# A change to a kernel

A Trainium2 kernel in raw Bass for eight cores. Each change is traced through the code before it is run; then its result is given, and at the end why.

## The inputs

From the reference program:

~~~python
kernel_name = 'mk_seq_preln_d1_jaxref_1024_35d2e1'
def setup_inputs(seed: int = 0):
    np.random.seed(seed)
    _w = jnp.asarray
    def _L0_attn_setup():
        import jax, jax.numpy as jnp
        import numpy as np
        EMBED = 1024
        N_HEAD = 16
        HEAD_DIM = EMBED // N_HEAD
        key = jax.random.key(seed)
        ks = jax.random.split(key, 9)
        def xavier(k, shape, fan_in, fan_out):
            bound = float(np.sqrt(6.0 / (fan_in + fan_out)))
            return jax.random.uniform(k, shape, jnp.float32, -bound, bound)
        x = jax.random.normal(ks[0], (4, 2048, EMBED), jnp.float32)
        wq = xavier(ks[1], (N_HEAD, EMBED, HEAD_DIM), EMBED, HEAD_DIM)
        wk = xavier(ks[2], (N_HEAD, EMBED, HEAD_DIM), EMBED, HEAD_DIM)
        wv = xavier(ks[3], (N_HEAD, EMBED, HEAD_DIM), EMBED, HEAD_DIM)
        bq = jnp.zeros((N_HEAD, 1, HEAD_DIM), jnp.float32)
        bk = jnp.zeros((N_HEAD, 1, HEAD_DIM), jnp.float32)
        bv = jnp.zeros((N_HEAD, 1, HEAD_DIM), jnp.float32)
        bnd = 1.0 / float(np.sqrt(EMBED))
        wo = jax.random.uniform(ks[4], (EMBED, EMBED), jnp.float32, -bnd, bnd)
        bo = jax.random.uniform(ks[5], (EMBED,), jnp.float32, -bnd, bnd)
        return {'x': x, 'wq': wq, 'bq': bq, 'wk': wk, 'bk': bk, 'wv': wv, 'bv': bv, 'wo': wo, 'bo': bo}
    _L0_attn_in = _L0_attn_setup()
    def _L0_ffn_setup():
        import jax, jax.numpy as jnp
        import numpy as np
        D_IN, D_HID = (1024, 4096)
        def _ternary(key, shape):
            return jax.random.randint(key, shape, -1, 2).astype(jnp.float32)
        def _tlin(x, w, s):
            return jnp.einsum('bsi,oi->bso', x, w) * s
        key = jax.random.key(seed)
        ks = jax.random.split(key, 12)
        inv = lambda fan: 1.0 / np.sqrt(fan).astype(np.float32)
        return {'x': jax.random.normal(ks[0], (4, 2048, D_IN), dtype=jnp.float32), 'w1_w': _ternary(ks[1], (D_HID, D_IN)), 'w1_s': jax.random.uniform(ks[2], (D_HID,), dtype=jnp.float32) * inv(D_IN), 'w2_w': _ternary(ks[3], (D_HID, D_IN)), 'w2_s': jax.random.uniform(ks[4], (D_HID,), dtype=jnp.float32) * inv(D_IN), 'h1_w': _ternary(ks[5], (D_HID, D_HID)), 'h1_s': jax.random.uniform(ks[6], (D_HID,), dtype=jnp.float32) * inv(D_HID), 'h2_w': _ternary(ks[7], (D_HID, D_HID)), 'h2_s': jax.random.uniform(ks[8], (D_HID,), dtype=jnp.float32) * inv(D_HID), 'w3_w': _ternary(ks[9], (D_IN, D_HID)), 'w3_s': jax.random.uniform(ks[10], (D_IN,), dtype=jnp.float32) * inv(D_HID)}
    _L0_ffn_in = _L0_ffn_setup()
    _d = {
        "L0_attn_x": _L0_attn_in["x"],
        "L0_attn_wq": _L0_attn_in["wq"],
        "L0_attn_bq": _L0_attn_in["bq"],
        "L0_attn_wk": _L0_attn_in["wk"],
        "L0_attn_bk": _L0_attn_in["bk"],
        "L0_attn_wv": _L0_attn_in["wv"],
        "L0_attn_bv": _L0_attn_in["bv"],
        "L0_attn_wo": _L0_attn_in["wo"],
        "L0_attn_bo": _L0_attn_in["bo"],
        "L0_ffn_w1_w": _L0_ffn_in["w1_w"],
        "L0_ffn_w1_s": _L0_ffn_in["w1_s"],
        "L0_ffn_w2_w": _L0_ffn_in["w2_w"],
        "L0_ffn_w2_s": _L0_ffn_in["w2_s"],
        "L0_ffn_h1_w": _L0_ffn_in["h1_w"],
        "L0_ffn_h1_s": _L0_ffn_in["h1_s"],
        "L0_ffn_h2_w": _L0_ffn_in["h2_w"],
        "L0_ffn_h2_s": _L0_ffn_in["h2_s"],
        "L0_ffn_w3_w": _L0_ffn_in["w3_w"],
        "L0_ffn_w3_s": _L0_ffn_in["w3_s"],
    }
    _x0 = _d["L0_attn_x"]
    _d["L0_attn_x"] = jax.random.normal(jax.random.fold_in(jax.random.key(seed), 1), (8, 2048, 1024), dtype=_x0.dtype)
    del _x0
    return _d
~~~

## The kernel

This version passes the check below. Parts that the changes do not touch are left out, as marked.

~~~python
import itertools
import numpy as np
from contextlib import ExitStack
import concourse.bass as bass
import concourse.mybir as mybir
from concourse.bass_utils import run_bass_kernel_spmd
F32 = mybir.dt.float32
BF16 = mybir.dt.bfloat16
AF = mybir.ActivationFunctionType
ALU = mybir.AluOpType
AX = mybir.AxisListType
B, S, D, H, E, HID = 8, 2048, 1024, 16, 64, 4096
KD = D // 128
KH = HID // 128
NPAIR = H // 2
TC = S // 128
QS = float(8.0 ** -0.5)
LN_EPS = 1e-5
THALF = S // 2
ARENA_SIZE = 211968
NBOTH = 4
UNITS = ([(j, h) for j in range(NBOTH) for h in range(2)] + [(j, 0) for j in range(NBOTH, 8)]
         + [(j, 1) for j in range(NBOTH, 8)])
BLOCKS = [(j, 2 * h + b) for j, h in UNITS for b in range(2)]
NB = len(BLOCKS)
NS = NB * TC
NPB = 8
KSTEP = 48
OSTART = 32 * (8 + NBOTH) + 12
VLAG = 4
VRUN = 4
TURN = 0.27
def side_items():
    out = []
    def window(a, b, *part):
        out.extend((x, a, b) for x in part)
    for j in range(1, 8):
        both = j <= NBOTH
        window(KSTEP * (j - 1), KSTEP * j - 4,
               *([("q", j - 1, 1)] if both else []), ("k", j, 0),
               *([("nq", j - 1, 1)] if both else []), ("k", j, 1), ("nk", j, 0), ("q", j, 0),
               ("nk", j, 1), *([("v", 2 * j - 2), ("v", 2 * j - 1)] if j <= 4 else []), ("nq", j, 0))
    window(7 * KSTEP, OSTART - 10, ("q", NBOTH, 1))
    for j in range(NBOTH, 7):
        window(7 * KSTEP, OSTART - 10, ("q", j + 1, 1), ("nq", j, 1))
    window(7 * KSTEP, OSTART - 10, ("nq", 7, 1))
    window(OSTART, OSTART + 70, *[("o", m) for m in range(KD)], ("l", 0), ("l", 1))
    return out
def rounds_of(item):
    return 1 if item[0] in ("nk", "nq") else KD
GROUPS = tuple((a, a + 2) for a in range(0, TC, 2))
LANDS = (7, 9, 11, 13, 16, 18.5, 21, 23, 25.5, 28, 33, 36, 38.5, 41, 43.5, 46, 37)
def input_order():
    jobs, users, left, came = {}, {}, {}, {}
    def job(name, eng, us, after, prio, lag):
        jobs[name] = (eng, us, prio, lag)
        left[name] = len(after)
        came[name] = 0.0
        for a in after:
            users.setdefault(a, []).append(name)
    for c in range(TC):
        g = [i for i, (a, b) in enumerate(GROUPS) if a <= c < b][0]
        job(("x", c), "in", 0.0, [], 0, 0.0)
        job(("bn", c), "DVE", 1.6, [("x", c)], (2, c), 0.1)
        job(("nz", c), "ACT", 1.19, [("nw", g)] + ([("tr", c - 4)] if c >= 4 else []), (1, c), 0.1)
        job(("tr", c), "PE", 0.55, [("nz", c)] + ([("kt", c - 2)] if c >= 2 else []), (0, c), 0.2)
        job(("kt", c), "ACT", 0.97, [("tr", c)], (1, c), 0.1)
        job(("v", c), "PE", 1.74, [("kt", c), ("wv", 0)] + ([("kv", c - 2)] if c >= 2 else []), (3, c), 0.2)
        job(("kv", c), "DVE", 0.7, [("v", c)], (3, c), 0.1)
    job(("wv", 0), "in", 0.0, [], 0, 0.0)
    for g, (a, b) in enumerate(GROUPS):
        job(("ve", g), "DVE", 0.2, [("bn", b - 1)], (1, g), 0.1)
        job(("rw", g), "ACT", 0.5, [("ve", g)], (0, g), 0.1)
        job(("nw", g), "DVE", 1.35, [("rw", g)], (0, g), 0.1)
    for x, (w, blk) in enumerate((("k", 0), ("q", 0), ("k", 1), ("q", 1), ("k", 2), ("k", 3))):
        after = [("kt", 4 * blk + 3)] + ([("kq", x - 1 if x == 5 else x - 2)] if x >= 2 else [])
        job(("qk", x), "PE", 1.74, after, (2 if x < 5 else 0, x), 0.2)
        job(("kq", x), "ACT", 0.7, [("qk", x)], (2 if x < 5 else 0, x), 0.1)
    for x, need in enumerate((("kq", 3), ("kq", 3), ("kq", 5))):
        job(("sq", x), "DVE", 0.75, [need] + ([("nm", 0)] if x == 2 else []), (2, 20 + x) if x < 2 else (0, 20), 0.1)
        job(("nm", x), "PE", 0.43, [("sq", x)] + ([("fm", x - 1)] if x else [("kq", 4)]), (1, x), 0.2)
        job(("fm", x), "DVE", 1.5, [("nm", x)], (2, 30 + x) if x < 2 else (0, 30), 0.1)
    soon = [(LANDS[n[1]] if n[0] == "x" else LANDS[TC] if n[0] == "wv" else 0.0, n) for n in jobs if not left[n]]
    ready = {"PE": [], "ACT": [], "DVE": []}
    busy = dict.fromkeys(ready, 0.0)
    order = {e: [] for e in ready}
    begun = {}
    now = 0.0
    nextc = {}
    while ("fm", 2) not in begun:
        for t, n in sorted(y for y in soon if y[0] <= now + 1e-9):
            soon.remove((t, n))
            if jobs[n][0] == "in":
                for u in users[n]:
                    left[u] -= 1
                    if not left[u]:
                        soon.append((now, u))
                continue
            ready[jobs[n][0]].append(n)
        if any(t <= now + 1e-9 for t, n in soon):
            continue
        for e in ready:
            can = [n for n in ready[e] if n[1] == nextc.get(n[0], 0)]
            if can and busy[e] <= now + 1e-9:
                n = min(can, key=lambda y: (jobs[y][2], y))
                ready[e].remove(n)
                nextc[n[0]] = n[1] + 1
                order[e].append(n)
                begun[n] = now
                busy[e] = now + jobs[n][1]
                for u in users.get(n, []):
                    left[u] -= 1
                    came[u] = max(came[u], busy[e] + jobs[n][3])
                    if not left[u]:
                        soon.append((came[u], u))
        later = [t for t, n in soon if t > now + 1e-9] + [b for b in busy.values() if b > now + 1e-9]
        now = min(later)
    values = [c for c in range(TC) if ("v", c) not in begun]
    evictions = [c for c in range(TC) if ("kv", c) not in begun and c not in values]
    return order, values, evictions
def pe_pick(ready, rank, val, now):
    best = None
    for n in ready:
        if n[0] == "S":
            return n
        if n[0] == "V":
            turn = n[2] != val["way"]
            if n[1] != val["next"][n[2]] or (turn and now < val["end"] + TURN - 1e-9):
                continue
            ahead = val["next"][n[2]] - val["next"][1 - n[2]]
            key = (rank[n][1] + (0.5 if turn else 0) + (50 if ahead >= VRUN else 0), 1, n[1])
        else:
            key = (rank[n][1], 0, 0)
        if best is None or key < best[0]:
            best = (key, n)
    return best[1] if best else None
def timetable(side, norms, late_values):
# ... lines 138 to 140 left out
    def job(name, eng, us, after, prio, lag=None):
        after = [a for a in after if a is not None]
        eng_of[name], took[name], left[name], rank[name] = eng, us, len(after), prio
        late[name] = {"PE": 0.27, "ACT": 0.08, "DVE": 0.1, "SP": 2.3}[eng] if lag is None else lag
        users.setdefault(name, [])
        for a in after:
            users.setdefault(a, []).append(name)
# ... lines 148 to 151 left out
        I, c = divmod(it, TC)
        j, qb = BLOCKS[I]
        h = qb // 2
        after = [("E", it - 2) if it >= 2 else None]
# ... lines 156 to 158 left out
        after = [("S", it)] + ([("V", it - NPB, 0), ("V", it - NPB, 1)] if it >= NPB else [])
# ... lines 160 to 162 left out
        after = [("E", it)] + ([("C", I - 1)] if c == 0 and I else [])
# ... lines 164 to 178 left out
    for x, (item, a, b) in enumerate(side):
# ... lines 180 to 188 left out
        for r in range(2 * nr):
# ... lines 190 to 192 left out
            if kind == "o" and r == 0:
                after += [("D", 2 * (8 + NBOTH) - 1)]
            job(("R", x, r), "PE", 0.216, after, (1, a + (b - a) * (want + r + 3) / total[a]))
        last = [("R", x, 2 * nr - 1)]
# ... lines 197 to 226 left out
    while n_left:
# ... lines 228 to 268 left out
        if ready["PE"] and busy["PE"] <= now + 1e-9:
            later.append(max(val["end"] + TURN, now + 0.02))
        if later:
            now = min(later)
# ... lines 273 to 275 left out
def build_nc():
    nc = bass.Bass("TRN2", target_bir_lowering=False)
    xst = nc.dram_tensor("xst", [128, KD * S], F32, kind="ExternalInput").ap()
    xtm_d = nc.dram_tensor("xtm", [TC, 128, D], F32, kind="ExternalInput").ap()
    wq_d = nc.dram_tensor("wq", [128, 8192], F32, kind="ExternalInput").ap()
    wk_d = nc.dram_tensor("wk", [128, 8192], F32, kind="ExternalInput").ap()
    wv_d = nc.dram_tensor("wv", [128, 8192], F32, kind="ExternalInput").ap()
    wo_d = nc.dram_tensor("wo", [128, 8192], F32, kind="ExternalInput").ap()
    bq_d = nc.dram_tensor("bq", [128, 8], F32, kind="ExternalInput").ap()
    bk_d = nc.dram_tensor("bk", [128, 8], F32, kind="ExternalInput").ap()
    bv_d = nc.dram_tensor("bvr", [128, D], F32, kind="ExternalInput").ap()
    bo_d = nc.dram_tensor("bo", [128, 8], F32, kind="ExternalInput").ap()
    w1_d = nc.dram_tensor("w1", [KH, 128, KD * 128], F32, kind="ExternalInput").ap()
    w2_d = nc.dram_tensor("w2", [KH, 128, KD * 128], F32, kind="ExternalInput").ap()
    h1_d = nc.dram_tensor("h1", [KH, 128, KH * 128], F32, kind="ExternalInput").ap()
    h2_d = nc.dram_tensor("h2", [KH, 128, KH * 128], F32, kind="ExternalInput").ap()
    w3_d = nc.dram_tensor("w3", [KD, 128, KH * 128], F32, kind="ExternalInput").ap()
    s1_d = nc.dram_tensor("s1", [128, KH], F32, kind="ExternalInput").ap()
    s2_d = nc.dram_tensor("s2", [128, KH], F32, kind="ExternalInput").ap()
    sh1_d = nc.dram_tensor("sh1", [128, KH], F32, kind="ExternalInput").ap()
    sh2_d = nc.dram_tensor("sh2", [128, KH], F32, kind="ExternalInput").ap()
    s3_d = nc.dram_tensor("s3", [128, KD], F32, kind="ExternalInput").ap()
    out_fm = nc.dram_tensor("out_fm", [128, KD * S], F32, kind="ExternalOutput").ap()
    x2hbm = nc.dram_tensor("x2hbm", [128, KD * S], F32, kind="Internal").ap()
    xn1d = nc.dram_tensor("xn1d", [128, KD * THALF], BF16, kind="Internal").ap()
    dend = nc.dram_tensor("dend", [64, 512], F32, kind="Internal").ap()
    bsp = [nc.dram_tensor("bsp%d" % b, [2, 128, 15 * 512], BF16, kind="Internal").ap()
           for b in range(4)]
    ones_c = nc.inline_tensor(np.ones((128, 128), np.float32), "ones_c").ap()
    ident_c = nc.inline_tensor(np.eye(128, dtype=np.float32), "ident_c").ap()
    bo_sb = nc.alloc_sbuf_tensor("bo_sb", [128, 8], F32)[:]
    s1_sb = nc.alloc_sbuf_tensor("s1_sb", [128, KH], F32)[:]
    s2_sb = nc.alloc_sbuf_tensor("s2_sb", [128, KH], F32)[:]
    sh1_sb = nc.alloc_sbuf_tensor("sh1_sb", [128, KH], F32)[:]
    sh2_sb = nc.alloc_sbuf_tensor("sh2_sb", [128, KH], F32)[:]
    s3_sb = nc.alloc_sbuf_tensor("s3_sb", [128, KD], F32)[:]
    arena_base = (nc.sbuf_base + 31) & ~31
    assert arena_base + ARENA_SIZE <= nc.sbuf_top, (arena_base, nc.sbuf_top)
    def at(name, offset, cols, dtype):
        return nc.alloc_sbuf_tensor_at(name, [128, cols], dtype, offset=arena_base + offset)[:]
    q_sb = at("q_sb", 0, NPAIR * S, BF16)
    k_sb = at("k_sb", 32768, NPAIR * S, BF16)
    v_sb = at("v_sb", 65536, TC * NPAIR * 192, BF16)
    wv_sb = at("wv_sb", 114688, 8192, BF16)
    wo_sb = at("wo_sb", 114688, 8192, BF16)
    wqk = at("wqk", 131072, 4096, BF16)
    xres = at("xres", 131072, 2048, F32)
    xt = at("xt", 139264, 4096, BF16)
    pbuf = at("pbuf", 143360, NPB * 1024, BF16)
    bvrep_sb = at("bvrep", 159744, 1024, F32)
    q2buf = [at("q2a", 174080, 1024, BF16), at("q2b", 163840, 1024, BF16)]
    sE = [at("sE0", 139264, 512, F32), at("sE1", 167936, 512, F32)]
    sO = [at("sO0", 141312, 512, F32), at("sO1", 169984, 512, F32)]
    rb = at("rb", 172032, 512, F32)
    xnh = [at("xnh0", 179200, 8192, BF16), at("xnh1", 195584, 8192, BF16)]
    xring = [at("xr_0", 16384, 4096, F32), at("xr_1", 49152, 4096, F32)]
    x2a = [at("x2a0", 32768, 4096, F32), at("x2a1", 65536, 4096, F32)]
    x2b = [at("x2b%d" % x, o, 2048, F32) for x, o in enumerate((57344, 90112, 106496, 40960))]
    lnacc = [at("lnacc0", 159744, 2048, F32), at("lnacc1", 147456, 2048, F32)]
    lnm = [at("lnm0", 81920, 1024, F32), at("lnm1", 159744, 1024, F32)]
    lnv = [at("lnv0", 86016, 1024, F32), at("lnv1", 163840, 1024, F32)]
    lntmp2 = [x[:, 0:1024] for x in lnacc]
    lntmp = [x[:, 1024:2048] for x in lnacc]
    sqt = at("sqt", 155648, 1024, F32)
    ident = at("ident", 176128, 128, BF16)
    ones_bf = at("ones_bf", 176384, 128, BF16)
    ones_f = at("ones_f", 176640, 128, F32)
    bqs = at("bqs", 177152, 8, F32)
    bks = at("bks", 177184, 8, F32)
    cneg = at("cneg", 177216, 16, F32)
    nmx = at("nmx", 177280, 32, F32)
    kmx = at("kmx", 177408, 8, F32)
    bst = at("bst", 177440, 192, F32)
    mv = at("mv", 178208, 32, F32)
    vare = at("vare", 178336, 16, F32)
    lnt = at("lnt", 178400, 16, F32)
    nwt = at("nwt", 178464, 16, F32)
    rstd = at("rstd", 178528, 16, F32)
    nmr = at("nmr", 178592, 16, F32)
    den = at("den", 178656, 8, F32)
    rden = at("rden", 178688, 8, F32)
    raw = at("raw", 114688, 2 * 8192, BF16)
    wsum = at("wsum", 147456, 5 * 2048, BF16)
    c1buf = at("c1buf", 167936, 512, F32)
    c2buf = at("c2buf", 169984, 512, F32)
    silu_t = [at("silu0", 167936, 1024, BF16), at("silu1", 169984, 1024, BF16)]
    btile = at("btile", 172032, 2 * 1024, BF16)
    MOFF = [s * 16384 for s in range(7)] + [179200, 195584]
    mats = [at("mat%d" % s, MOFF[s], 8192, BF16) for s in range(9)]
    x2r = [at("x2r%d" % s, MOFF[s], 2048, F32) for s in range(9)]
    ostg = [at("ostg%d" % s, MOFF[s] + 8192, 2048, F32) for s in range(9)]
    def xin(c):
        return xring[(c // 4) % 2][:, (c % 4) * 1024:(c % 4 + 1) * 1024]
    qk0 = [("k", 0), ("q", 0), ("k", 1), ("q", 1), ("k", 2), ("k", 3)]
    qk0_bank = (4, 5, 4, 5, 4, 0)
    n = {"v": 0}
    es = ExitStack()
    with es:
        s_v = es.enter_context(nc.semaphore("s_v"))
        def vop(v, meth, *a, **kw):
            v.wait_ge(s_v, n["v"])
            getattr(v, meth)(*a, **kw).then_inc(s_v, 1)
            n["v"] += 1
            return n["v"]
        units, blocks = UNITS, BLOCKS
        side = side_items()
        items = [x for x, a, b in side]
        idx_of = {it_: x for x, it_ in enumerate(items)}
        norms = [("nq", 0, 0), ("nk", 0, 0), ("nk", 0, 1)] + [x for x in items if x[0] in ("nq", "nk")]
        norm_no = {x: i for i, x in enumerate(norms)}
        pf_before = [sum(1 for y in items[:x] if y[0] != "o") for x in range(len(items) + 1)]
        first, late_values, late_evictions = input_order()
        steps = timetable(side, norms, late_values)
        rounds_until, seen = {}, {}
        for p in itertools.chain(*steps["PE"]):
            if p[0] == "V":
                seen[p[1]] = seen.get(p[1], 0) + 1
                rounds_until[p[1]] = sum(seen.values())
        wloads = [("k", 0, 2), ("q", 0, 0), ("k", 1, 3), ("q", 1, 1)]
        for j in range(2, 8):
            wloads += [("k", j, 2 + j % 2), ("q", j, j % 2)]
        wloads += [("q4", 4, 2), ("q4", 5, 0), ("q4", 6, 3)]
        wbuf = {}
        wcnt = [0] * 4
        for w, j, b in wloads:
            wcnt[b] += 1
            wbuf[(w, j)] = (b, 16 * wcnt[b])
        def wkey(w, j, h):
            return ("q4", j) if w == "q" and h == 1 and 4 <= j <= 6 else (w, j)
        def last_user(w, j):
            us = [x for x, y in enumerate(items) if y[0] in ("q", "k") and wkey(*y) == (w, j)]
            return max(us) + 1 if us else 0
        def vbase(c, j):
            return (((j // 4) * TC + c) * 4 + j % 4) * 192
        def v_out(c, grp):
            o = vbase(c, 4 * grp)
            return v_sb[:, o:o + 768].rearrange("p (j t e) -> p j t e", t=3, e=64)[:, :, 0:3:2, :]
        def x2p(b, m):
            if b < 2:
                return x2a[b][:, m * 512:(m + 1) * 512]
            return x2b[2 * (b - 2) + m // 4][:, (m % 4) * 512:(m % 4 + 1) * 512]
        sem = {}
        for nm in ("x0", "x1", "x2", "x3", "x4", "x5", "x6", "x7", "bqk", "bv", "cst", "id", "on",
                   "wv0", "wv1", "wo", "wb0", "wb1", "wb2", "wb3", "vone", "bqs",
                   "bst", "bag", "ve", "lnl", "rt", "nw", "ap", "xt", "t", "te", "qp", "qe", "vp", "vev",
                   "sq", "n", "rd", "km", "cn",
                   "scx", "exp", "rnd", "ev", "pd", "ab", "pf", "da", "rc", "db", "dc", "ml",
                   "xr0", "xr1", "xr2", "xr3", "x2e", "st0", "st1", "va", "lnx", "rl", "xn0",
                   "wp", "sqa", "l1", "l1r", "ln1", "acc1", "va1", "rl1"):
            sem[nm] = es.enter_context(nc.semaphore("a_" + nm))
        NP = 16
        NP3 = KD // 2
        worder = [m for i in range(NP) for m in (i, i + NP)]
        stages = []
        free = [7, 8]
        cur = dict(zip(("B11", "B22", "T1", "T3", "T4", "T6", "T7"), range(7)))
        g0 = 0
        for hf in range(2):
            stages.append(("w12", hf, dict(cur), list(free), None, None))
            for lay in ("h1", "h2"):
                nxt = {"B11": free[0], "B22": free[1], "T1": cur["T1"], "T3": cur["T3"],
                       "T4": cur["T4"], "T6": cur["B22"], "T7": cur["B11"]}
                stages.append((lay, hf, dict(cur), list(free), nxt, g0))
                free = [cur["T6"], cur["T7"]]
                cur = nxt
                g0 += NP
            stages.append(("w3", hf, dict(cur), list(free), None, g0))
            g0 += NP3
        GH = 2 * NP + NP3
        xn = [mats[7], mats[stages[3][3][0]]]
        xr_o = [stages[3][3][1], stages[7][3][1]]
        lsrc = {"h1": h1_d, "h2": h2_d, "w3": w3_d}
        lsc = {"h1": sh1_sb, "h2": sh2_sb}
        psrc = []
        for lay, hf, ins_, fr, nxt, gb in stages:
            if lay in ("h1", "h2"):
                psrc += [(lay, i, i + NP) for i in range(NP)]
            elif lay == "w3":
                psrc += [(lay, i, i + NP3) for i in range(NP3)]
        SN = {"S5": 0, "S2": 1, "S1": 2, "S6": 3, "S7": 4}
        def ssum(name):
            return wsum[:, SN[name] * 2048:(SN[name] + 1) * 2048]
        def ablk(g, name):
            o = (g % 2) * 8192 + {"A11": 0, "A12": 1, "A21": 2, "A22": 3}[name] * 2048
            return raw[:, o:o + 2048]
        def wslot(idx):
            o = 8192 + 4096 + (idx % 4) * 1024
            return raw[:, o:o + 1024]
        def pt(p):
            o = (p % 2) * 1024
            return btile[:, o:o + 512], btile[:, o + 512:o + 1024]
        def bound(lay, hf):
            return None if lay is None else hf * 2 + (1 if lay == "h2" else 0)
        for nm in ("w1", "w2", "m5", "m2", "m3", "m4", "m1", "m6", "m7",
                   "silu", "y5", "b12", "b21", "b22", "b11",
                   "gate", "t12", "T", "s", "x1s", "ca", "c22", "cb", "c11",
                   "S5", "S2", "S1", "S6", "S7",
                   "top0", "top1", "bot0", "bot1", "wl0", "wl1", "wl2", "wl3",
                   "sp0", "sp1", "ldB12", "ldB21", "bkT1", "bkT3", "bkT4", "bkT6", "bkT7",
                   "xsp", "xn1", "xr12", "xr21", "xr22", "xr11", "o12", "o21", "o22", "o11"):
            sem[nm] = es.enter_context(nc.semaphore("f_" + nm))
        with nc.psum_tensor("ps_f", [128, 4096], F32) as ps_f:
            def bank(g, name):
                o = (g % 2) * 2048 + {"Y": 0, "Z": 1, "X": 2, "W": 3}[name] * 512
                return ps_f[:, o:o + 512]
            def half(c, which):
                o = (c % 2) * 2048 + which * 1024
                return ps_f[:, o:o + 1024]
            def pbank(b):
                return ps_f[:, b * 512:(b + 1) * 512]
            with nc.Block() as blk:
                def xres_load(g, x):
                    b, m = (x % 2, x // 2) if x < 16 else (2 + (x - 16) // 8, x % 8)
                    if x >= 4:
                        g.wait_ge(sem["x2e"], x - 3)
                    g.dma_start(xres[:, (x % 4) * 512:(x % 4 + 1) * 512],
                                xst[:, m * S + b * 512: m * S + (b + 1) * 512]
                                ).then_inc(sem["xr%d" % (x % 4)], 16)
                @blk.gpsimd
                def _(g):
                    def load_w(w, j):
                        b, val = wbuf[(w, j)]
                        src = (wk_d if w == "k" else wq_d)[:, j * 1024:(j + 1) * 1024]
                        g.dma_start(wqk[:, b * 1024:(b + 1) * 1024], src).then_inc(sem["wb%d" % b], 16)
                    def load_v(grp):
                        g.dma_start(wv_sb.rearrange("p (k n c) -> p k n c", n=2, c=512)[:, :, grp, :],
                                    wv_d.rearrange("p (k n c) -> p k n c", n=2, c=512)[:, :, grp, :]
                                    ).then_inc(sem["wv%d" % grp], 16)
                    g.dma_start(ident, ident_c).then_inc(sem["id"], 16)
                    load_w("k", 0)
                    load_w("q", 0)
                    g.dma_start(ones_bf, ones_c).then_inc(sem["on"], 16)
                    g.wait_ge(sem["xt"], 6)
                    load_v(0)
# ... lines 510 to 512 left out
                    load_v(1)
                    content = {b: (w, j) for w, j, b in wloads[:4]}
                    for w, j, b in wloads[4:]:
                        u = last_user(*content[b])
                        if u:
# ... lines 518 to 521 left out
                        content[b] = (w, j)
                        if j in (6, 7) and w != "q4":
                            g.wait_ge(sem["pd"], idx_of[("v", 7)] + 1)
                            g.wait_ge(sem["vp"], TC)
# ... lines 526 to 531 left out
                def _(sy):
                    def load_x(c):
                        if c >= 8:
                            sy.wait_ge(sem["xt"], c - 7)
                        sy.dma_start(xin(c), xtm_d[c]).then_inc(sem["x%d" % (c % 8)], 16)
# ... lines 537 to 548 left out
                    def den_rows(I):
                        sy.wait_ge(sem["ev"], 2 * (I + 1))
                        if I >= 1:
                            sy.wait_ge(sem["rc"], I)
                        sy.dma_start(den[:, 0:4], sE[I % 2][64:65, :]).then_inc(sem["da"], 16)
                        sy.dma_start(den[:, 4:8], sO[I % 2][0:1, :]).then_inc(sem["da"], 16)
                    def den_rep(I):
                        sy.wait_ge(sem["rc"], I + 1)
                        sy.dma_start(dend[2 * I], rden[:, 0:4]).then_inc(sem["db"], 16)
                        sy.dma_start(dend[2 * I + 1], rden[:, 4:8]).then_inc(sem["db"], 16)
                        sy.wait_ge(sem["db"], 32 * (I + 1))
                        if I >= 1:
                            sy.wait_ge(sem["ml"], 2 * I)
                        sy.dma_start(rb[0:64, :], dend[2 * I:2 * I + 1].partition_broadcast(64)
                                     ).then_inc(sem["dc"], 16)
                        sy.dma_start(rb[64:128, :], dend[2 * I + 1:2 * I + 2].partition_broadcast(64)
                                     ).then_inc(sem["dc"], 16)
                    def store_x2(m, b):
                        sy.wait_ge(sem["x2e"], 2 * m + b + 1)
                        sy.dma_start(x2hbm[:, m * S + b * 512: m * S + (b + 1) * 512],
                                     x2p(b, m)).then_inc(sem["st0"], 16)
# ... lines 570 to 585 left out
                def _(t):
# ... lines 587 to 639 left out
                        ins.then_inc(sem["n"], 1)
                    for kind, x in first["PE"]:
                        if kind == "tr":
                            transposes(x)
                        elif kind == "qk":
                            first_qk(x)
                        elif kind == "nm":
                            first_norm(x)
                        else:
                            v_chunk(x)
                    def scores(it):
                        I, c = it // TC, it % TC
                        j, qb = blocks[I]
                        if it == 0:
                            t.wait_ge(sem["qe"], 6)
                            t.wait_ge(sem["te"], TC)
                        elif it % 32 == 0:
                            need = [("q", j, qb // 2)] + ([("k", j, 1)] if j else [])
                            t.wait_ge(sem["pf"], max(pf_before[idx_of[y] + 1] for y in need))
                        if it >= 2:
                            t.wait_ge(sem["exp"], it - 1)
                        ins = None
                        for hh in range(2):
                            p0 = hh * 64
                            ins = t.matmul(
                                pbank(2 * (it % 2) + hh),
                                k_sb[p0:p0 + 64, j * S + c * 128: j * S + (c + 1) * 128],
                                q_sb[p0:p0 + 64, j * S + qb * 512: j * S + (qb + 1) * 512],
                                start=True, stop=True)
                        ins.then_inc(sem["scx"], 1)
                    val = {"way": 0, "n": 0}
                    def values(a, o):
                        I, c = a // TC, a % TC
                        j, qb = blocks[I]
                        n = val["n"]
                        if o != val["way"]:
                            t.wait_ge(sem["rnd"], n)
                        t.wait_ge(sem["exp"], a + 1)
                        if a == 0:
                            t.wait_ge(sem["rd"], 3)
                            t.wait_ge(sem["vone"], 1)
                        elif c == 0:
                            t.wait_ge(sem["ev"], 2 * I)
                        if I == 0:
                            t.wait_ge(sem["vev"], c + 1)
                        if c == 0 and j == 4:
                            t.wait_ge(sem["vone"], 2)
                            t.wait_ge(sem["pf"], pf_before[idx_of[("v", 7)] + 1])
                        ins = None
                        for p0 in (0, 64):
                            hh = (p0 // 64) ^ o
                            v0 = vbase(c, j) + hh * 64
                            ins = t.matmul(
                                pbank(4 + hh), v_sb[p0:p0 + 64, v0:v0 + 128],
                                pbuf[p0:p0 + 64, (a % NPB) * 1024 + hh * 512:(a % NPB) * 1024 + (hh + 1) * 512],
                                start=(n == 32 * I), stop=(n == 32 * I + 31))
                        ins.then_inc(sem["rnd"], 1)
                        val["way"], val["n"] = o, n + 1
                    def banks_free(x):
                        if x == 0:
                            t.wait_ge(sem["vev"], TC)
                        elif items[x - 1][0] == "o":
                            t.wait_ge(sem["x2e"], 2 * items[x - 1][1] + 2)
                        else:
                            t.wait_ge(sem["pf"], pf_before[x])
                    def side_operands(item, u, p0, k):
                        kind = item[0]
                        if kind in ("q", "k"):
                            b, val = wbuf[wkey(*item)]
                            h = item[2]
                            return (wqk[p0:p0 + 64, b * 1024 + k * 128: b * 1024 + (k + 1) * 128],
                                    xnh[h][p0:p0 + 64, k * 1024 + u * 512: k * 1024 + (u + 1) * 512])
                        if kind == "v":
                            c = 2 * item[1] + u
                            return (xnh[c // 8][p0:p0 + 64, k * 1024 + (c % 8) * 128:
                                                k * 1024 + (c % 8 + 1) * 128],
                                    wv_sb[p0:p0 + 64, k * 1024 + 512: k * 1024 + 1024])
                        if kind == "o":
                            m = item[1]
                            return (wo_sb[p0:p0 + 64, m * 1024 + k * 128: m * 1024 + (k + 1) * 128],
                                    q_sb[p0:p0 + 64, k * S + u * 512: k * S + (u + 1) * 512])
                        return (ones_bf[p0:p0 + 64, :],
                                q2buf[norm_no[item] % 2][p0:p0 + 64, u * 512:(u + 1) * 512])
                    def side_round(x, r):
                        item = items[x]
                        kind = item[0]
                        if kind == "l":
                            banks_free(x)
                            t.wait_ge(sem["acc1"], 2 * (item[1] + 1))
                            t.wait_ge(sem["cst"], 16 * 7)
                            t.matmul(pbank(6), ones_f, lnacc[0][:, item[1] * 1024: item[1] * 1024 + 512],
                                     start=True, stop=True)
                            t.matmul(pbank(7), ones_f, lnacc[0][:, item[1] * 1024 + 512: item[1] * 1024 + 1024],
                                     start=True, stop=True).then_inc(sem["pd"], 1)
                            return
                        nr = 1 if kind in ("nq", "nk") else KD
                        if r == 0:
                            banks_free(x)
                            if kind in ("q", "k"):
                                b, val = wbuf[wkey(*item)]
                                t.wait_ge(sem["wb%d" % b], val)
                            elif kind == "v":
                                t.wait_ge(sem["wv1"], 16)
                            elif kind == "o":
                                t.wait_ge(sem["wo"], 16 * 4)
                                t.wait_ge(sem["ml"], 2 * 24)
                            else:
                                t.wait_ge(sem["sq"], norm_no[item] + 1)
                        second = r >= nr
                        if r == nr:
                            t.wait_ge(sem["ab"], x + 1)
                        k = r % nr
                        ins = None
                        for p0 in (0, 64):
                            u = (p0 // 64) ^ (1 if second else 0)
                            lhs, rhs = side_operands(item, u, p0, k)
                            ins = t.matmul(pbank(6 + u), lhs, rhs, start=(k == 0 and not second),
                                           stop=(k == nr - 1 and second))
                        if r == nr - 1:
                            ins.then_inc(sem["ab"], 1)
                        elif r == 2 * nr - 1:
                            ins.then_inc(sem["pd"], 1)
                    for it in range(NS):
                        scores(it)
                        for kind, x, r in steps["PE"][it]:
                            if kind == "V":
                                values(x, r)
                            elif kind == "vs":
                                v_chunk(x)
                            else:
                                side_round(x, r)
                @blk.scalar
                def _(sc):
                    def rstd_rows(g):
                        r = slice(*GROUPS[g])
                        sc.wait_ge(sem["ve"], g + 1)
                        sc.activation(lnt[:, r], vare[:, r], AF.Ln).then_inc(sem["lnl"], 1)
                        sc.wait_ge(sem["lnl"], g + 1)
                        sc.activation(lnt[:, r], lnt[:, r], AF.Exp, scale=-0.5).then_inc(sem["rt"], 1)
                    def normalize(c):
                        sc.wait_ge(sem["ap"], c // 2 + 1)
                        if c >= 4:
                            sc.wait_ge(sem["t"], c - 3)
                        sc.activation(xt[:, (c % 4) * 1024:(c % 4 + 1) * 1024], xin(c), AF.Identity,
                                      scale=rstd[:, c:c + 1], bias=nmr[:, c:c + 1]).then_inc(sem["xt"], 1)
                    def keep_t(c):
                        sc.wait_ge(sem["t"], c + 1)
                        sc.activation(
                            xnh[c // 8].rearrange("p (k s) -> p k s", s=1024)[:, :, (c % 8) * 128:(c % 8 + 1) * 128],
                            ps_f[:, (c % 2) * 1024:(c % 2 + 1) * 1024].rearrange("p (k s) -> p k s", s=128),
                            AF.Copy).then_inc(sem["te"], 1)
                    def keep_qk(x):
                        w, blk_ = qk0[x]
                        sc.wait_ge(sem["bqs"], 2)
                        sc.wait_ge(sem["qp"], x + 1)
                        sc.activation((q_sb if w == "q" else k_sb)[:, blk_ * 512:(blk_ + 1) * 512],
                                      pbank(qk0_bank[x]), AF.Identity, scale=QS,
                                      bias=(bqs if w == "q" else bks)[:, 0:1]).then_inc(sem["qe"], 1)
                    for kind, x in first["ACT"]:
                        if kind == "rw":
                            rstd_rows(x)
                        elif kind == "nz":
                            normalize(x)
                        elif kind == "kt":
                            keep_t(x)
                        else:
                            keep_qk(x)
                    for it in range(NS):
                        if it % 32 == 0:
                            sc.wait_ge(sem["cn"], it // 32 + 1)
                        sc.wait_ge(sem["scx"], it + 1)
                        if it >= NPB:
                            sc.wait_ge(sem["rnd"], rounds_until[it - NPB])
                        u = it // 32
                        sc.activation(pbuf[:, (it % NPB) * 1024:(it % NPB + 1) * 1024],
                                      ps_f[:, (it % 2) * 1024:(it % 2 + 1) * 1024], AF.Exp,
                                      bias=cneg[:, u:u + 1]).then_inc(sem["exp"], 1)
                        if ("RT", 0) in steps["ACT"][it]:
                            sc.wait_ge(sem["va"], 2)
                            sc.activation(lnv[0], lnv[0], AF.Ln).then_inc(sem["lnx"], 1)
                            sc.wait_ge(sem["lnx"], 1)
                            sc.activation(lnv[0], lnv[0], AF.Exp, scale=-0.5).then_inc(sem["rl"], 1)
                def ln_mean_var(v, h, b, p0, p1, done_sem):
                    mb = lnm[h][:, b * 512:(b + 1) * 512]
                    vb = lnv[h][:, b * 512:(b + 1) * 512]
                    vop(v, "tensor_scalar_mul", mb, p0, 1.0 / D)
                    vop(v, "tensor_mul", vb, mb, mb)
                    v.wait_ge(s_v, n["v"])
                    v.scalar_tensor_tensor(vb, p1, 1.0 / D, vb, ALU.mult, ALU.subtract).then_inc(done_sem, 1)
                def ln_newton(v, h, ue, y):
                    vop(v, "tensor_mul", ue, ue, y)
                    vop(v, "tensor_mul", ue, ue, y)
                    vop(v, "tensor_scalar", ue, ue, -0.5, 1.5, ALU.mult, ALU.add)
                    vop(v, "tensor_mul", y, y, ue)
                def ln_apply(v, h, m, b, x, done_sem):
                    tmp = lntmp[h][:, (x % 2) * 512:(x % 2 + 1) * 512]
                    vop(v, "tensor_sub", tmp, x2p(2 * h + b, m), lnm[h][:, b * 512:(b + 1) * 512])
                    v.wait_ge(s_v, n["v"])
                    v.tensor_mul(mats[7 + h][:, m * 1024 + b * 512: m * 1024 + (b + 1) * 512], tmp,
                                 lnv[h][:, b * 512:(b + 1) * 512]).then_inc(done_sem, 1)
                @blk.vector
                def _(v):
                    vones = v_sb.rearrange("p (s t e) -> p s t e", t=3, e=64)
                    v.memset(vones[:, 0:64, 1, :], 1.0).then_inc(sem["vone"], 1)
                    v.wait_ge(sem["bqk"], 32)
                    v.tensor_scalar_mul(bqs, bqs, QS).then_inc(sem["bqs"], 1)
                    v.tensor_scalar_mul(bks, bks, QS).then_inc(sem["bqs"], 1)
                    def stats(c):
                        v.wait_ge(sem["x%d" % (c % 8)], 16 * (c // 8 + 1))
                        for hh in range(2):
                            v.bn_stats(bst[:, 12 * c + 6 * hh: 12 * c + 6 * hh + 6],
                                       xin(c)[:, hh * 512:(hh + 1) * 512]).then_inc(sem["bst"], 1)
                        v.wait_ge(sem["bst"], 2 * c + 2)
                        v.bn_aggr(mv[:, 2 * c:2 * c + 2], bst[:, 12 * c:12 * c + 12]
                                  ).then_inc(sem["bag"], 1)
                    def var_eps(g):
                        a, b = GROUPS[g]
                        v.wait_ge(sem["bag"], b)
                        v.tensor_scalar_add(vare[:, a:b], mv[:, 2 * a + 1:2 * b:2], LN_EPS
                                            ).then_inc(sem["ve"], 1)
# ... lines 860 to 874 left out
                    def keep_v(c):
                        v.wait_ge(sem["vp"], c + 1)
                        if c == 0:
                            v.wait_ge(sem["bv"], 16)
                        v.tensor_add(v_out(c, 0),
                                     pbank(6 + c % 2).rearrange("p (j t e) -> p j t e", t=2, e=64),
                                     bvrep_sb[:, 0:512].rearrange("p (j t e) -> p j t e", t=2, e=64)
                                     ).then_inc(sem["vev"], 1)
                    def squares(y):
                        x = norm_no[y]
                        kind, j, h = y
                        if x >= 5:
                            v.wait_ge(sem["pd"], idx_of[norms[x - 2]] + 1)
                        elif x >= 2:
                            v.wait_ge(sem["n"], x - 1)
                        src = (q_sb if kind == "nq" else k_sb)[:, j * S + h * 1024: j * S + (h + 1) * 1024]
                        v.tensor_mul(q2buf[x % 2], src, src).then_inc(sem["sq"], 1)
# ... lines 892 to 904 left out
                    def first_max(x):
                        v.wait_ge(sem["n"], x + 1)
                        v.reduce_max(nmx[:, x:x + 1], ps_f[:, 2048:3072], axis=AX.X).then_inc(sem["rd"], 1)
                        v.wait_ge(sem["rd"], x + 1)
                        guard(norms[x])
# ... lines 910 to 926 left out
                    def keep_block(I):
                        v.wait_ge(sem["rnd"], 2 * TC * (I + 1))
                        if I >= 2:
                            v.wait_ge(sem["ml"], 2 * (I - 1))
                        v.tensor_copy(sE[I % 2], pbank(4)).then_inc(sem["ev"], 1)
                        v.tensor_copy(sO[I % 2], pbank(5)).then_inc(sem["ev"], 1)
                    def recip(I):
                        v.wait_ge(sem["da"], 32 * (I + 1))
                        v.reciprocal(rden, den).then_inc(sem["rc"], 1)
                    def divide(I):
                        j, qb = blocks[I]
                        o = j * S + qb * 512
                        v.wait_ge(sem["dc"], 32 * (I + 1))
                        v.tensor_mul(q_sb[0:64, o:o + 512], sE[I % 2][0:64, :], rb[0:64, :]).then_inc(sem["ml"], 1)
                        v.tensor_mul(q_sb[64:128, o:o + 512], sO[I % 2][64:128, :], rb[64:128, :]).then_inc(sem["ml"], 1)
                    def finish(x):
                        item = items[x]
# ... lines 944 to 1024 left out
                    def unit(x):
                        b, m = 2 + x // 8, x % 8
                        y = 16 + x
                        v.wait_ge(sem["wp"], x + 1)
                        v.wait_ge(sem["xr%d" % (y % 4)], 16 * (y // 4 + 1))
                        v.scalar_tensor_tensor(x2p(b, m), pbank((6, 7, 4, 5)[x % 4]), bo_sb[:, m:m + 1],
                                               xres[:, (y % 4) * 512:(y % 4 + 1) * 512], ALU.add, ALU.add
                                               ).then_inc(sem["x2e"], 1)
# ... lines 1033 to 1064 left out
                def _(sc):
                    for x in range(16):
                        b, m = 2 + x // 8, x % 8
                        sc.wait_ge(sem["x2e"], 16 + x + 1)
                        if x >= 2:
                            sc.wait_ge(sem["acc1"], 4 + x - 1)
                        if x == 0:
                            sc.wait_ge(sem["rnd"], 2 * NS)
                        sc.activation(sqt[:, (x % 2) * 512:(x % 2 + 1) * 512], x2p(b, m), AF.Square
                                      ).then_inc(sem["sqa"], 1)
                def ln1_sums(t, b, pb):
                    t.wait_ge(sem["acc1"], 4 + 8 * (b + 1))
                    t.matmul(pbank(pb), ones_f, lnacc[1][:, b * 1024: b * 1024 + 512],
                             start=True, stop=True)
                    t.matmul(pbank(pb + 1), ones_f, lnacc[1][:, b * 1024 + 512: b * 1024 + 1024],
                             start=True, stop=True).then_inc(sem["l1"], 1)
                @blk.tensor
                def _(t):
                    for x in range(16):
                        b, m = 2 + x // 8, x % 8
                        if x == 0:
                            t.wait_ge(sem["pf"], pf_before[len(items)])
                            t.wait_ge(sem["ml"], 2 * (NB - 1))
                        elif x == 2:
                            t.wait_ge(sem["ev"], 2 * NB)
                        elif x >= 4:
                            t.wait_ge(sem["x2e"], 16 + x - 3)
                        if x == 8:
                            t.wait_ge(sem["ml"], 2 * NB)
                        ins = None
                        for j in range(NPAIR):
# ... lines 1096 to 1104 left out
                def _(g):
                    def top(p):
                        lay, r0, r1 = psrc[p]
                        if p >= 2:
                            g.wait_ge(sem["m3"], p - 1)
                            g.wait_ge(sem["S5"], p - 1)
                            g.wait_ge(sem["S1"], p - 1)
                            g.wait_ge(sem["S6"], p - 1)
                            g.wait_ge(sem["S7"], p - 1)
                        g.dma_start(raw[:, (p % 2) * 8192:(p % 2) * 8192 + 4096],
                                    lsrc[lay][r0]).then_inc(sem["top%d" % (p % 2)], 16)
# ... lines 1116 to 1128 left out
                    def wtile(hf, idx):
                        c, second = idx // 2, idx % 2
                        m = worder[c - hf * 2 * NP]
                        old = idx - 4
                        if old >= hf * 4 * NP:
                            g.wait_ge(sem["w2" if old % 2 else "w1"], old // 2 + 1)
                        g.dma_start(wslot(idx), (w2_d if second else w1_d)[m]
                                    ).then_inc(sem["wl%d" % (idx % 4)], 16)
                    for hf in range(2):
# ... lines 1138 to 1146 left out
                        if hf == 0:
                            for x in range(16, 24):
                                xres_load(g, x)
                            g.wait_ge(sem["rnd"], 2 * NS)
                            g.wait_ge(sem["ml"], 2 * (NB - 1))
                            g.wait_ge(sem["dc"], 32 * NB)
                        for q in range(4):
# ... lines 1154 to 1199 left out
                            def load_x2(i, w, r, nn):
                                o = (i + r * NP3) * S + hf * 1024 + nn * 512
                                p = (2 * r + nn) * 512
                                sy.dma_start(x2r[xo][:, p:p + 512], x2hbm[:, o:o + 512]
                                             ).then_inc(sem["xr" + w], 16)
# ... lines 1205 to 1226 left out
                    def product(dst, wt, mat, start, done, kwait=None):
                        ins = None
                        for k in range(NP):
                            if k == NP - 1 and kwait is not None:
                                t.wait_ge(*kwait)
                            ins = t.matmul(dst, wt[:, k * 128:(k + 1) * 128],
                                           mat[:, k * 512:(k + 1) * 512],
                                           start=(start and k == 0), stop=(k == NP - 1),
                                           skip_group_check=not start)
                        ins.then_inc(sem[done], 1)
# ... lines 1237 to 1320 left out
                def _(sc):
                    sc.wait_ge(sem["ml"], 2 * NB)
                    for lay, hf, mi, fr, nxt, gb in stages:
                        if lay == "w12":
# ... lines 1325 to 1383 left out
                    def wait_top(g):
                        v.wait_ge(sem["top%d" % (g % 2)], 16 * (g // 2 + 1))
                    def wait_bot(g):
                        v.wait_ge(sem["bot%d" % (g % 2)], 16 * (g // 2 + 1))
                    def sums_52(g):
                        wait_top(g)
                        if g >= 1:
                            v.wait_ge(sem["m5"], g)
                        v.tensor_add(ssum("S5"), ablk(g, "A11"), ablk(g, "A12")).then_inc(sem["S5"], 1)
                        wait_bot(g)
                        if g >= 1:
                            v.wait_ge(sem["m2"], g)
                        v.tensor_add(ssum("S2"), ablk(g, "A21"), ablk(g, "A22")).then_inc(sem["S2"], 1)
                    def sum_1(g):
                        if g >= 1:
                            v.wait_ge(sem["m1"], g)
                        v.tensor_add(ssum("S1"), ablk(g, "A11"), ablk(g, "A22")).then_inc(sem["S1"], 1)
                    def sums_67(g):
                        if g >= 1:
                            v.wait_ge(sem["m6"], g)
                        v.tensor_sub(ssum("S6"), ablk(g, "A21"), ablk(g, "A11")).then_inc(sem["S6"], 1)
                        if g >= 1:
                            v.wait_ge(sem["m7"], g)
                        v.tensor_sub(ssum("S7"), ablk(g, "A12"), ablk(g, "A22")).then_inc(sem["S7"], 1)
# ... lines 1408 to 1568 left out
def kernel(**inputs):
    ins = inputs
    x = np.asarray(ins["L0_attn_x"], np.float32)
    def stage_w(wmat):
        WT = np.ascontiguousarray(np.asarray(wmat, np.float32).T)
        kin, kout = WT.shape
        KC, MT = kin // 128, kout // 128
        return np.ascontiguousarray(
            WT.reshape(KC, 128, MT, 128).transpose(2, 1, 0, 3).reshape(MT, 128, KC * 128))
# ... lines 1578 to 1626 left out
~~~

## The check

Each version is built for the chip and then run in the instruction-level simulator with its race detector on. The run must end, and the outputs must be finite and agree with the reference within bounds. A version can fail by a data race, a semaphore race, a deadlock, NaN or inf, wrong values, a read of memory that it has not written, or a refusal by the build. The simulator fills memory that was never written with NaN and refuses most reads of bytes that still belong to an earlier tile.

## Change 1, to the kernel above

~~~diff
--- before.py
+++ after.py
@@ -18,18 +18,18 @@
 LN_EPS = 1e-5
 THALF = S // 2
 ARENA_SIZE = 211968
-NBOTH = 4
+NBOTH = 5
 UNITS = ([(j, h) for j in range(NBOTH) for h in range(2)] + [(j, 0) for j in range(NBOTH, 8)]
          + [(j, 1) for j in range(NBOTH, 8)])
 BLOCKS = [(j, 2 * h + b) for j, h in UNITS for b in range(2)]
 NB = len(BLOCKS)
 NS = NB * TC
 NPB = 8
-KSTEP = 48
+KSTEP = 60
 OSTART = 32 * (8 + NBOTH) + 12
 VLAG = 4
 VRUN = 4
-TURN = 0.27
+TURN = 0.3
 def side_items():
     out = []
     def window(a, b, *part):
@@ -394,14 +394,14 @@
         wloads = [("k", 0, 2), ("q", 0, 0), ("k", 1, 3), ("q", 1, 1)]
         for j in range(2, 8):
             wloads += [("k", j, 2 + j % 2), ("q", j, j % 2)]
-        wloads += [("q4", 4, 2), ("q4", 5, 0), ("q4", 6, 3)]
+        wloads += [("q4", 5, 0), ("q4", 6, 3)]
         wbuf = {}
         wcnt = [0] * 4
         for w, j, b in wloads:
             wcnt[b] += 1
             wbuf[(w, j)] = (b, 16 * wcnt[b])
         def wkey(w, j, h):
-            return ("q4", j) if w == "q" and h == 1 and 4 <= j <= 6 else (w, j)
+            return ("q4", j) if w == "q" and h == 1 and NBOTH <= j <= 6 else (w, j)
         def last_user(w, j):
             us = [x for x, y in enumerate(items) if y[0] in ("q", "k") and wkey(*y) == (w, j)]
             return max(us) + 1 if us else 0
~~~

### Trace

1. The hunks, without judgement.
- `NBOTH` 4→5: changes `UNITS`, `BLOCKS`, `OSTART`, the `both` items of `side_items`, and the `"o"` job's dependence on `("D", 2 * (8 + NBOTH) - 1)`.
- `KSTEP` 48→60: the side windows. `TURN` 0.27→0.3: the timetable's way-turn cost.
- `wloads` loses `("q4", 4, 2)`: buffers of `wqk` and counts of `wb2`.
- `wkey`: the q4 range now starts at `NBOTH`.

2. Units by hand. Units 0 to 9 are (0,0),(0,1) to (4,0),(4,1). Units 10, 11, 12 are (5,0),(6,0),(7,0). Units 13, 14, 15 are (5,1),(6,1),(7,1). There are still 16 units, 32 blocks and 512 iterations. Block 24 is (7, quarter 0) and block 25 is (7, quarter 1), iterations 384 to 415. `OSTART` is 32·13+12 = 428; before it was 396.

3. Weight buffers. Does ("q",4,1) find its weights? It is now in window j=5, and `wkey` gives ("q",4), buffer 0. The next load there is ("q",6), whose `last_user(*content[b])` now covers ("q",4,1). Next on buffer 0 is ("q4",5), after the users of ("q",6); ("q4",6) takes buffer 3 after ("k",7). ("q",7,1) keeps ("q",7) in buffer 1. Counts come from `wcnt`, so the removed load leaves no stale wait.

4. Norm order. For j=1 to 5 the items give nq(j-1,1) then nq(j,0); then nq(6,0), nq(7,0), nq(5,1), nq(6,1), nq(7,1). That is the order of the units, which ACT's `sc.wait_ge(sem["cn"], it // 32 + 1)` relies on. Total norms are unchanged.

5. Windows. `7 * KSTEP` is 420 and `OSTART - 10` is 418, so the last windows have width -2. The ("k",7) window is 360 to 416, while unit 12 begins at iteration 384; ("q",5,1) is needed at 416. Can PE stop in `scores(384)` on `pf` for rounds issued later? That depends on whether `S` is gated on those items in lines 156 to 158 of `timetable`, which are left out. `rank` is only a priority in `pe_pick`, so a late window alone does not establish a deadlock. This stays undecided and carries little weight.

6. Memory under the later start. `x2a[0]` covers `k_sb` j=0 to 3, and `x2a[1]`, `lnm[0]` and `lnv[0]` cover the first value group. Units 0 to 7 use those and end at iteration 255, long before 428. `xring` over `q_sb` and `k_sb` j≥4 belongs to the input phase. No new overlap follows.

7. The output projection's operands. Rounds read `q_sb[p0:p0 + 64, k * S + u * 512: ...]`, k = 0 to 7, u = 0 and 1. These must be the divided values written by `divide(I)`. For k=7 the writers are blocks 24 and 25. Each block adds 2 to `ml`, so their completion is `ml` = 52.

8. The wait is `t.wait_ge(sem["ml"], 2 * 24)`, that is 48. With `NBOTH` 4 the last half-0 block was 23, so 48 was exact. With 5, blocks 0 to 25 are needed, and 48 covers only 0 to 23. The timetable entry `("D", 25)` sets positions in the instruction lists; it is not a semaphore.

9. Does another wait cover blocks 24 and 25? `banks_free` for the first o waits on `pf` of nq(7,1), which does not name the divides. Values of block 26 waited on `ev` 52, from `keep_block(25)`, whose own wait is `ml` ≥ 2·24 = 48. Values of block 27 begin at a = 432 and wait on `ev` 54. `keep_block(26)` waits directly on `ml` ≥ 50; block 25's divide probably precedes it in VectorE order, which would then order it too.

10. Correction to treating step 9 as settled: o could be safe if its k=7 round falls after values(432). That values pair needs `C` of block 26, hence all of iteration 431's values. The o rounds become eligible after D 25, around iteration 428, and spread 8·16 rounds over 70 iterations, about two per iteration. Round r=7 then lands near 432, before block 27's values. The exact place rests on hidden lines of `timetable`. The first round has p0=0 reading u=0 and p0=64 reading u=1, so both blocks 24 and 25 are touched.

11. Remaining places. The tail's `ml` waits use `NB`, unchanged. `TURN` affects only order.

12. Weighing. The undersized count leaves VectorE's writes of `q_sb` pair 7 by `divide(24)` and `divide(25)` unordered with TensorE's o reads at k=7. The timing likely places the divide first, so values may even be right, but the Trainium skill says engines synchronize only through semaphores. The forecast is a data race; a deadlock from the late windows ranks behind, since its lines are unseen.

Verdict before the run: it fails with a data race (chance of passing: 14 in 100).

### Result

The version failed with a data race.

~~~text
RaceCondition: Single-core race (core 0)
READ(q_sb_43) without proper synchronization with prior op WRITE(q_sb_43) which is DVE instruction #379, but this READ is only synchronized with DVE instructions through #376.
Prior Instruction I-10363 : DVE TensorTensor out=[dt.bfloat16@q_sb_43_set+1063424:[[16384, 64], [1, 512]]] in=[dt.float32@sO1_58_set+32768:[[512, 64], [1, 512]], dt.float32@rb_59_set+32768:[[512, 64], [1, 512]]] op=AluOpType.mult  update:S[a_ml]++1
Current Instruction I-6870 :  PE Matmult out=[dt.float32@ps_f_set+3584:[[4096, 128], [1, 512]]] in=[dt.bfloat16@q_sb_43_set+1063424:[[16384, 64], [1, 512]], dt.bfloat16@wo_sb_47_set+525184:[[8192, 64], [1, 128]]] start_tensor_calc=False stop_tensor_calc=False tile_size=(64, 128) tile_position=(64, 0)  update:S[a_ab]++1
~~~

## Trying a fix

Steps 7 and 8 found it: `2 * 24` stops at block 23, so DVE #379, block 25's second `ml` multiply, is unordered with the k=7 read; #376 is the last covered. The wait must follow `NBOTH` to 52; no other printed wait shows this slip.

~~~diff
--- before.py
+++ after.py
@@ -743,5 +743,5 @@
                             elif kind == "o":
                                 t.wait_ge(sem["wo"], 16 * 4)
-                                t.wait_ge(sem["ml"], 2 * 24)
+                                t.wait_ge(sem["ml"], 2 * 2 * (8 + NBOTH))
                             else:
                                 t.wait_ge(sem["sq"], norm_no[item] + 1)
~~~

Two increments for each of 26 blocks make 52, so every first-half write of `q_sb` precedes the output projection. The timetable already places those rounds after `("D", 25)`, and that divide needs no later o round, so a deadlock is unlikely. A literal tied to four double units in a left-out line, or a buffer reused later in the run, could still surface; that risk is modest. Chance of passing: 85 in 100.

The patched version passed the check.

The run confirms that a count of 52 removes the race and that the longer wait does not deadlock in the simulator; it was not run on a chip. The patch cures the fault and keeps the whole change. The wait stands at round 0, so the first item's rounds k = 0 to 6 give up any overlap with the divides of blocks 24 and 25, whose results only k = 7 reads. No other printed place needs mending.

## Why change 1 failed

The rule is from the Trainium skill's architecture page: engines run in parallel and synchronize only through semaphores. Before the change `NBOTH` was 4, so 12 units, 24 blocks, preceded the second halves of the later pairs, and the literal 48 was exact. The `"D"` dependence only places instructions in the timetable, so a chip could also read `q_sb` before the divide writes it; not run.

The trace in hindsight. Steps 7 and 8 decided it: 52 needed, 48 waited for.

Step 12 is likely false in "writes of `q_sb` pair 7 by `divide(24)` and `divide(25)` unordered": the k = 7 round reads block 24 first, at p0 = 0, and the report names only block 25, with order through #376. The `ev` wait of 52 that step 9 quotes likely covers `divide(24)` by VectorE order; step 9 took from it only the `ml` wait of 48.

Step 10's "The first round has p0=0 reading u=0 and p0=64 reading u=1, so both blocks 24 and 25 are touched" is false of round 0: there k = 0, so it reads pair 0, blocks 0 and 1. It holds for r = 7, the first round that reads pair 7.

Steps 5 and 10 rested on left-out lines of `timetable`. The message confirms step 10's concern that round 7 can come before an ordering wait. Step 5's deadlock doubt is settled for the simulator: the patched version keeps the same windows and ends.

To carry over. When a constant that sets how many blocks precede a stage changes, recompute every literal semaphore count that guards that stage, and do not take a dependence in the build-time timetable for a wait.
